# A change to a kernel

A Trainium2 kernel in raw Bass. Each change is traced through the code before it is run; then its result is given, and at the end why.

## The inputs

From the reference program:

~~~python
kernel_name = 'mk_adaln_d1_jaxref_r8_b87bcb'
_drawn_inputs = setup_inputs
def setup_inputs(seed: int=0):
    np.random.seed(seed)
    _w = jnp.asarray
    def _L0_attn_setup():
        import jax, jax.numpy as jnp
        import numpy as np
        NHEAD = 8
        ATTN_EPS = 1e-06
        LN_EPS = 1e-05
        def _layernorm(y, g, b):
            mu = jnp.mean(y, axis=-1, keepdims=True)
            var = jnp.var(y, axis=-1, keepdims=True)
            return (y - mu) * jax.lax.rsqrt(var + LN_EPS) * g + b
        key = jax.random.key(seed)
        ks = jax.random.split(key, 6)
        B, L, D = (2, 1024, 128)
        s = 1.0 / np.sqrt(D)
        return {'x': jax.random.normal(ks[0], (B, L, D), jnp.float32), 'Wq': jax.random.normal(ks[1], (D, D), jnp.float32) * s, 'Wm': jax.random.normal(ks[2], (D, D), jnp.float32) * s, 'W1': jax.random.normal(ks[3], (D, 2 * D), jnp.float32) * s, 'W2': jax.random.normal(ks[4], (2 * D, D), jnp.float32) * (1.0 / np.sqrt(2 * D)), 'g1': jnp.ones((D,), jnp.float32), 'b1': jnp.zeros((D,), jnp.float32), 'g2': jnp.ones((D,), jnp.float32), 'b2': jnp.zeros((D,), jnp.float32)}
    _L0_attn_in = _L0_attn_setup()
    def _L0_ffn_setup():
        import jax, jax.numpy as jnp
        import numpy as np
        key = jax.random.key(seed)
        k0, k1, k2, k3 = jax.random.split(key, 4)
        B, S, D, F, E = (8, 256, 128, 256, 8)
        x = jax.random.normal(k0, (B, S, D), dtype=jnp.float32)
        Wg = jax.random.normal(k1, (D, E), dtype=jnp.float32) * 0.02
        W1 = jax.random.normal(k2, (E, D, F), dtype=jnp.float32) * 0.02
        W2 = jax.random.normal(k3, (E, F, D), dtype=jnp.float32) * 0.02
        return {'x': x, 'Wg': Wg, 'W1': W1, 'W2': W2}
    _L0_ffn_in = _L0_ffn_setup()
    _L0_c = _w((lambda *s: np.random.randn(*s).astype(np.float32) * 0.05)(2, 128))
    _L0_wmod = _w((lambda *s: np.random.randn(*s).astype(np.float32) * 0.05)(128, 6 * 128) * 128 ** (-0.5))
    _d = {'L0_attn_x': _L0_attn_in['x'], 'L0_attn_Wq': _L0_attn_in['Wq'], 'L0_attn_Wm': _L0_attn_in['Wm'], 'L0_attn_W1': _L0_attn_in['W1'], 'L0_attn_W2': _L0_attn_in['W2'], 'L0_attn_g1': _L0_attn_in['g1'], 'L0_attn_b1': _L0_attn_in['b1'], 'L0_attn_g2': _L0_attn_in['g2'], 'L0_attn_b2': _L0_attn_in['b2'], 'L0_ffn_Wg': _L0_ffn_in['Wg'], 'L0_ffn_W1': _L0_ffn_in['W1'], 'L0_ffn_W2': _L0_ffn_in['W2'], 'L0_c': _L0_c, 'L0_wmod': _L0_wmod}
    _x0 = _d['L0_attn_x']
    _d['L0_attn_x'] = jax.random.normal(jax.random.fold_in(jax.random.key(seed), 1), (2, 2048, 128), dtype=_x0.dtype)
    del _x0
    return _d
def setup_inputs(seed=0):
    import zlib
    import numpy as np
    out = dict(_drawn_inputs(seed))
    spreads = {'L0_attn_g1': (1.0, 0.2),
     'L0_attn_b1': (0.0, 0.334),
     'L0_attn_g2': (1.0, 0.2),
     'L0_attn_b2': (0.0, 0.332)}
    factors = {'L0_ffn_Wg': 8.0, 'L0_ffn_W1': 8.0, 'L0_ffn_W2': 8.0}
    for name, (base, spread) in spreads.items():
        noise = np.random.default_rng([zlib.crc32(name.encode()), seed]).standard_normal(out[name].shape)
        drawn = base * np.exp(spread * noise) if base else spread * noise
        out[name] = jnp.asarray(drawn.astype(out[name].dtype))
    for name, factor in factors.items():
        out[name] = (out[name] * factor).astype(out[name].dtype)
    return out
~~~

## The kernel

This version passes the check below. Parts that the changes do not touch are left out, as marked.

~~~python
from contextlib import ExitStack
import concourse.bass as bass
from concourse import mybir
F32 = mybir.dt.float32
BF16 = mybir.dt.bfloat16
I32 = mybir.dt.int32
ALU = mybir.AluOpType
ACT = mybir.ActivationFunctionType
AX = mybir.AxisListType
P = 128
B, L, D = 2, 2048, 128
H, HD = 8, 16
E, F = 8, 256
CAP = B * L // E
TB = L // P
NT = B * TB
GT = 4
# ... lines 18 to 22 left out
BITS = 3
HALF = 15
ROUNDS = HALF // BITS
NC = 2 ** BITS
DV = 5
EARLY = 4
NI = NT + E - 1
R = 16
RO = 12
# ... lines 32 to 39 stand in the diff
            return ctx.enter_context(nc.psum_tensor(name, [P, 512], F32))
        def sem(name):
            return ctx.enter_context(nc.semaphore(name))
        x_sb = sb("x_sb", [P, NT, D])
# ... lines 44 to 48 left out
        wg = sb("wg", [P, E]); wmod_sb = sb("wmod_sb", [P, 6 * D]); cT = sb("cT", [P, B])
        rows = sb("rows", [P, 4, D])
        wmT = sb("wmT", [P, D])
        wmx = sb("wmx", [P, D + F])
# ... lines 53 to 63 stand in the diff
        gaR = sb("gaR", [P, B, D]); gbR = sb("gbR", [P, B, D]); sgn = sb("sgn", [P, B, D]); modr = sb("modr", [P, B, 5 * D])
        rA = sb("rA", [P, B, D]); rB = sb("rB", [P, B, D]); rC = sb("rC", [P, B, D]); rD = sb("rD", [P, B, D])
        cbR = sb("cbR", [P, B, D]); dgb = sb("dgb", [P, D])
# ... lines 67 to 70 left out
        gts = sb("gts", [P, B, P]); kvt = sb("kvt", [P, B, P]); mall = sb("mall", [P, B, D + F])
        z = sb("z", [P, 2, GT * H]); qp = sb("qp", [P, 2, W]); qT = sb("qT", [P, 2, W])
        hid = sb("hid", [P, 2, 2, W]); ssq = sb("ssq", [P, 2, 2 * GT]); yv = sb("yv", [P, 2, 2 * GT]); yr = sb("yr", [P, 2, 2 * GT])
# ... lines 74 to 87 stand in the diff
        inv = sb("inv", [P, 3, NI]); idf = sb("idf", [P, NT])
        gidx = sb("gidx", [P, NT], I32)
        flag = sb("flag", [P, NT]); wslot = sb("wslot", [P, NI])
        expf = sb("expf", [P, B, TB]); item = sb("item", [P, NT])
        endi = sb("endi", [P, E], I32); enext = sb("enext", [P, E]); eplus = sb("eplus", [P, E])
        eidf = sb("eidf", [P, NI]); eid = sb("eid", [P, NI], I32)
        tilf = sb("tilf", [P, NI]); tsl = sb("tsl", [P, NI], I32)
# ... lines 95 to 97 left out
        def take(name, width):
            at = used[name]
            used[name] = at + width
            return spaces[name][:, at:at + width]
# ... lines 102 to 113 left out
        junk = hT[:, :, :].rearrange("p a c -> p (a c)").bitcast(BF16).rearrange("p (n c) -> p n c", c=B * P)
# ... lines 115 to 117 left out
        pT, pF, pQ0, pQ1, pH0, pH1, pG, pL = (psum(n) for n in ("pT", "pF", "pQ0", "pQ1", "pH0", "pH1", "pG", "pL"))
        pQ, pH, pGL = (pQ0, pQ1), (pH0, pH1), (pG, pL)
        names = """ld_c ld_mod ld_attn ld_moe consts
            silu_exp silu_done mod_cols cols_ready mod_rows rows_read wmT_ready wmT_done wmw1_ready wmx_done qb_ready prep_done rows_done
            stats1 rs1 xn1 tx hT_done q_ready neg_done exp_done feat_done tf ft_done gt_done acc_done
# ... lines 123 to 129 stand in the diff
        S = {n: sem(n) for n in names}
        ld_x = [sem(f"ld_x{g}") for g in range(G)]
        gathered = [sem(f"gathered{k}") for k in range(R)]
        scattered = [sem(f"scattered{k}") for k in range(RO)]
        block = ctx.enter_context(nc.Block())
        def bgroup(t, g):
            return t[:, g * GT:(g + 1) * GT, :]
        def row4(r):
            return r.unsqueeze(1).to_broadcast([P, GT, D])
# ... lines 139 to 163 left out
        def _(gp):
            n = 0
            def link(ins):
                nonlocal n
                n += 1
                ins.then_inc(S["pool"], 1)
                gp.wait_ge(S["pool"], n)
            gp.memset(ident[:, :], 0.0)
            gp.memset(ones[:, :], 1.0)
            gp.memset(onesb[:, :], 1.0)
            gp.memset(same16[:, :], 1.0)
# ... lines 175 to 184 stand in the diff
            gp.affine_select(out=ident[:, :], in_=ident[:, :], compare_op=ALU.not_equal, fill=1.0, base=0,
# ... lines 186 to 191 stand in the diff
            gp.iota(eplus[:, :], pattern=[[1, E]], base=1, channel_multiplier=0, allow_small_or_imprecise_dtypes=True)
            gp.iota(iota[:, :], pattern=[[1, P]], base=0, channel_multiplier=0, allow_small_or_imprecise_dtypes=True)
            gp.iota(iotaj[:, :], pattern=[[1, NI]], base=0, channel_multiplier=0, allow_small_or_imprecise_dtypes=True)
            for b in range(B):
                gp.iota(val[:, 0, b * TB:(b + 1) * TB], pattern=[[0, TB]], base=b * L, channel_multiplier=TB,
# ... lines 197 to 209 stand in the diff
            def rs_a(g):
                gp.wait_ge(S["stats1"], g + 1)
                rsqrt(rs[:, g, :], mv[:, g, :, 1], ve[:, g, :], 1.0, LN_EPS, GT).then_inc(S["rs1"], 1)
# ... lines 213 to 225 left out
            def qprime(g):
# ... lines 227 to 230 left out
                gp.tensor_tensor(qp[:, g % 2, :].rearrange("p (t c) -> p t c", c=HD),
                                 bgroup(feat, g).rearrange("p t (h c) -> p (t h) c", c=HD),
                                 z[:, g % 2, :].unsqueeze(2).to_broadcast([P, GT * H, HD]), ALU.mult).then_inc(S["qp_done"], 1)
# ... lines 234 to 257 left out
            gp.wait_ge(S["keys"], 1)
# ... lines 259 to 262 left out
            for q in range(POOLQ, 4):
                for t in range(q * nq, (q + 1) * nq):
                    last = gp.tensor_scalar(ohlo[:, t, :], iota[:, :], lo[:, t:t + 1], None, ALU.is_equal)
                last.then_inc(S["lo_ready"], 1)
            gp.wait_ge(S["slots_done"], 1)
            gp.wait_ge(S["tab_done"], 16 * 2 * G)
            def gather(t):
                gp.indirect_dma_start(row[:, t % R, :], None, table[:, :], bass.IndirectOffsetOnAxis(gidx[:, t:t + 1], 0),
                                      bounds_check=B * L - 1, oob_is_err=False).then_inc(gathered[t % R], 16)
# ... lines 272 to 283 left out
        def _(act):
# ... lines 285 to 290 left out
            act.activation(ec[:, :], cT[:, :], ACT.Exp, scale=-1.0).then_inc(S["silu_exp"], 1)
            act.wait_ge(S["cols_ready"], 1)
            def a_hT(g):
# ... lines 294 to 297 left out
                act.activation(hT[:, g % 2, :], pT[:, :], ACT.Identity, bias=colm[:, 0, b:b + 1],
                               scale=colm[:, 1, b:b + 1]).then_inc(S["hT_done"], 1)
            def a_exp(g):
# ... lines 301 to 303 left out
                act.activation(ex[:, g % 2, :], pQ[g % 2][:, :], ACT.Relu, scale=-1.0).then_inc(S["neg_done"], 1)
                act.wait_ge(S["neg_done"], g + 1)
                act.activation(ex[:, g % 2, :], ex[:, g % 2, :], ACT.Exp, scale=-1.0).then_inc(S["exp_done"], 1)
            def a_ft(g):
                act.wait_ge(S["tf"], g + 1)
                act.copy(bgroup(feat, g), pF[:, :].rearrange("p (t d) -> p t d", d=D)).then_inc(S["ft_done"], 1)
            def a_gts(b):
                act.wait_ge(S["gt_done"], GB * (b + 1))
                act.copy(gts[:, b, :], pGL[b][:, 0:P]).then_inc(S["gts_done"], 1)
            def a_mall(b):
                act.wait_ge(S["mall_ready"], b + 1)
                act.copy(mall[:, b, :], pH1[:, 0:D + F]).then_inc(S["mall_done"], 1)
            for s in range(G + 3):
                if s < G:
                    a_hT(s)
                if s == 0:
                    act.wait_ge(S["mod_rows"], 1)
                    lv = pL[:, :].rearrange("p (b n) -> p b n", b=B)
                    for b in range(B):
                        act.copy(modr[:, b, 0:4 * D], pH[b][:, :])
                    act.activation(cbR[:, :, :], lv[:, :, 0:D], ACT.Identity, bias=ones[:, 0:1])
                    act.copy(modr[:, :, 4 * D:5 * D], lv[:, :, D:2 * D]).then_inc(S["rows_read"], 1)
# ... lines 326 to 333 left out
            def a_qT(g):
# ... lines 335 to 337 left out
                act.copy(qT[:, g % 2, :], pF[:, :]).then_inc(S["qT_done"], 1)
# ... lines 339 to 343 left out
            def a_square(g, k, ready, done):
# ... lines 345 to 347 left out
                for t in range(GT):
                    last = act.activation(sqj[:, g % 2, k * GT + t, :], pQ[k][:, t * D:(t + 1) * D], ACT.Square,
                                          accum_out=ssq[:, g % 2, k * GT + t:k * GT + t + 1])
                last.then_inc(S[done], 1)
            def a_h2(g):
# ... lines 353 to 356 left out
                act.activation(h2T[:, g % 2, :], pT[:, :], ACT.Identity, bias=colm[:, 2, b:b + 1],
                               scale=colm[:, 3, b:b + 1]).then_inc(S["h2_done"], 1)
# ... lines 359 to 370 left out
            act.wait_ge(S["lmax"], 1)
            act.activation(pe_[:, :, :, :].rearrange("p b e t -> p (b e t)"), m1[:, :, :, :].rearrange("p b e t -> p (b e t)"),
                           ACT.Exp).then_inc(S["exp2"], 1)
            for n in range(2 * ROUNDS):
                k = n // ROUNDS
                act.wait_ge(S["keys"], k + 1)
                if n:
                    act.wait_ge(S["digits"], 2 * n)
                keys = (khi, klo)[k]
                for j in range(DV, NC):
# ... lines 381 to 386 stand in the diff
            def a_w(i):
                e = act.value_load(eid[0:1, i:i + 1], min_val=0, max_val=E - 1)
                act.copy(wcur[:, i % RW:i % RW + 1, :], ew[:, bass.ds(e, 1), 0:F]).then_inc(S["w_done"], 1)
# ... lines 390 to 407 left out
        def _(te):
            te.wait_ge(S["consts"], 1)
            te.wait_ge(S["silu_done"], 1)
            te.wait_ge(S["ld_mod"], 16)
            for n, j in enumerate((0, 1, 3, 4)):
                mm = te.matmul(pG[:, 2 * n:2 * n + 2], wmod_sb[:, j * D:(j + 1) * D], siluT[:, :], start=True, stop=True)
            mm.then_inc(S["mod_cols"], 1)
            te.wait_ge(S["silu_done"], 2)
            def p_tx(g):
# ... lines 417 to 419 left out
                for t in range(GT):
                    mm = te.transpose(pT[:, t * P:(t + 1) * P], xn[:, g, t, :], ident[:, :])
                mm.then_inc(S["tx"], 1)
# ... lines 423 to 427 left out
            def p_tf(g):
# ... lines 429 to 431 left out
                for t in range(GT):
                    mm = te.transpose(pF[:, t * P:(t + 1) * P], featT[:, (g * GT + t) * P:(g * GT + t + 1) * P], ident[:, :])
                mm.then_inc(S["tf"], 1)
            def p_gt(g):
                b = g // GB
                te.wait_ge(S["ft_done"], g + 1)
                for t in range(GT):
                    mm = te.matmul(pGL[b][:, 0:P], xn[:, g, t, :], feat[:, g * GT + t, :],
                                   start=(g % GB == 0 and t == 0), stop=(g % GB == GB - 1 and t == GT - 1))
                mm.then_inc(S["gt_done"], 1)
# ... lines 442 to 451 left out
            for s in range(G + 3):
                if s < G:
                    p_tx(s)
                if s == 0:
# ... lines 456 to 459 left out
                    mm.then_inc(S["mod_rows"], 1)
# ... lines 461 to 470 left out
                if s == 5:
                    te.wait_ge(S["rows_read"], 1)
                    te.transpose(pH0[:, 0:P], wm[:, :], ident[:, :]).then_inc(S["wmT_ready"], 1)
                    for b in range(B):
                        mm = te.matmul(pH1[:, b * P:(b + 1) * P], saB[:, b, :], wq[:, :], start=True, stop=True)
                    mm.then_inc(S["qb_ready"], 1)
# ... lines 477 to 483 left out
            def p_den(g):
# ... lines 485 to 490 left out
                mm.then_inc(S["den_ready"], 1)
            def p_tq(g):
# ... lines 493 to 495 left out
                for t in range(GT):
                    mm = te.transpose(pF[:, t * P:(t + 1) * P], qp[:, g % 2, t * P:(t + 1) * P], ident[:, :])
                mm.then_inc(S["tq"], 1)
            def p_y1(g):
# ... lines 500 to 505 left out
                for t in range(GT):
                    mm = te.matmul(pQ0[:, t * D:(t + 1) * D], qT[:, g % 2, t * P:(t + 1) * P], mall[:, b, 0:D],
                                   start=True, stop=True)
                mm.then_inc(S["y1_ready"], 1)
# ... lines 510 to 514 left out
                for f in range(2):
                    mm = te.matmul(pH[f][:, :], mall[:, b, D + f * P:D + (f + 1) * P], qT[:, g % 2, :], start=True, stop=True)
                mm.then_inc(S["m1_ready"], 1)
            def p_y2(g):
# ... lines 519 to 522 left out
                for t in range(GT):
                    for f in range(2):
                        mm = te.matmul(pQ1[:, t * D:(t + 1) * D], hid[:, g % 2, f, t * P:(t + 1) * P], w2[:, f, :],
                                       start=(f == 0), stop=(f == 1))
                mm.then_inc(S["y2_ready"], 1)
            def p_tx3(g):
# ... lines 529 to 531 left out
                for t in range(GT):
                    mm = te.transpose(pT[:, t * P:(t + 1) * P], xn[:, g, t, :], ident[:, :])
                mm.then_inc(S["tx3"], 1)
            def p_lg(g):
                te.wait_ge(S["h2_done"], g + 1)
                for t in range(GT):
                    k = g * GT + t
                    mm = te.matmul(pL[:, k * E:(k + 1) * E], h2T[:, g % 2, t * P:(t + 1) * P], wg[:, :], start=True, stop=True)
                mm.then_inc(S["lg_ready"], 1)
# ... lines 541 to 555 left out
            te.wait_ge(S["probs"], 1)
            for b in range(B):
                mm = te.transpose(pT[:, b * P:(b + 1) * P], pr[:, b, :, :].rearrange("p e t -> p (e t)"), ident[:, :])
            mm.then_inc(S["prt_ready"], 1)
# ... lines 560 to 589 stand in the diff
                if q >= POOLQ:
                    te.wait_ge(S["lo_ready"], q - POOLQ + 1)
                mm = te.matmul(pG[:, 0:2 * NT], ohlo[:, t, :], ohi[:, t, :, :].rearrange("p v j -> p (v j)"),
                               start=(t == 0), stop=(t == NT - 1))
            mm.then_inc(S["inv_ready"], 1)
            def p_xt(t):
                te.wait_ge(gathered[t % R], 16 * (t // R + 1))
                te.transpose((pT, pF)[t % 2][:, 0:P], row[:, t % R, 0:D], ident[:, :]).then_inc(S["xt_ready"], 1)
            def p_up(i):
# ... lines 599 to 601 left out
                for f in range(2):
                    mm = te.matmul(pH[i % 2][:, f * P:(f + 1) * P], wcur[:, i % RW, f * P:(f + 1) * P],
                                   xt[:, bass.ds(k, 1), :], start=True, stop=True)
                mm.then_inc(S["up_ready"], 1)
            def p_down(i):
# ... lines 607 to 609 left out
                for f in range(2):
                    mm = te.matmul(pQ[i % 2][:, 0:D], eh[:, i % 2, f * P:(f + 1) * P], ew[:, bass.ds(e, 1), F + f * D:F + (f + 1) * D],
                                   start=(f == 0), stop=(f == 1))
                mm.then_inc(S["y_ready"], 1)
# ... lines 614 to 619 left out
            for t in range(NT):
                mm = te.matmul(pL[:, 0:3 * NI], ohlo[:, t, :], ohw[:, t, :, :].rearrange("p v j -> p (v j)"),
                               start=(t == 0), stop=(t == NT - 1))
            mm.then_inc(S["inv_ready"], 1)
# ... lines 624 to 630 left out
        def _(dve):
            n = 0
            def link(ins):
                nonlocal n
                n += 1
                ins.then_inc(S["dve"], 1)
                dve.wait_ge(S["dve"], n)
            def stats(g, ready):
                for t in range(GT):
                    last = dve.bn_stats(bn[:, g, t, :], x_sb[:, g * GT + t, :])
                link(last)
                for t in range(GT):
                    last = dve.bn_aggr(mv[:, g, t, :], bn[:, g, t, :])
                return last.then_inc(S[ready], 1)
            def normalise(g):
                for t in range(GT):
                    last = dve.tensor_scalar(xn[:, g, t, :], x_sb[:, g * GT + t, :], mv[:, g, t, 0:1],
                                             rs[:, g, t:t + 1], ALU.subtract, ALU.mult)
# ... lines 649 to 655 left out
            def v_feat(g):
                dve.wait_ge(S["exp_done"], g + 1)
                dve.scalar_tensor_tensor(featT[:, g * W:(g + 1) * W], pQ[g % 2][:, :], 0.0, ex[:, g % 2, :], ALU.max, ALU.add,
                                         accum_out=ksp[:, g:g + 1]).then_inc(S["feat_done"], 1)
            v_stats1(0)
            v_stats1(1)
            dve.wait_ge(S["consts"], 1)
# ... lines 663 to 671 left out
            last.then_inc(S["silu_done"], 1)
# ... lines 673 to 677 left out
            dve.tensor_scalar(saB[:, 1, :], ones[:, :], colm[:, 0, 1:2], None, ALU.mult).then_inc(S["cols_ready"], 1)
# ... lines 679 to 712 left out
            def prep_gb():
# ... lines 714 to 716 left out
                last.then_inc(S["rows_done"], 1)
                clamp(gbR[:, :, :], modr[:, :, 4 * D:5 * D])
                dve.tensor_tensor(dgb[:, :], gbR[:, 1, :], gbR[:, 0, :], ALU.subtract)
            def v_ksum(b):
# ... lines 721 to 723 left out
                dve.tensor_scalar(kdiag[:, b, :], ident[:, :], ksum[:, b:b + 1], None, ALU.mult).then_inc(S["ks_done"], 1)
            def v_kvt(b):
                dve.wait_ge(S["kv_ready"], b + 1)
                dve.tensor_tensor(kvt[:, b, :], pH0[:, 0:P], same16[:, :], ALU.mult).then_inc(S["kvt_done"], 1)
# ... lines 728 to 758 left out
            def v_u1(g):
                dve.wait_ge(S["sq1"], g + 1)
                dve.tensor_tensor(u1[:, g % 3], pQ0[:, :].rearrange("p (t d) -> p t d", d=D), row4(rB[:, g // GB, :]),
# ... lines 762 to 766 left out
            def v_x1(g):
                dve.wait_ge(S["yr_done"], g + 1)
                dve.wait_ge(S["acc_done"], g + 1)
                for u, n in ((u1[:, g % 3], 0), (u2[:, g % 2], GT)):
                    for t in range(GT):
                        x1 = x_sb[:, g * GT + t, :]
                        last = dve.scalar_tensor_tensor(x1, u[:, t, :], yr[:, g % 2, n + t:n + t + 1], x1, ALU.mult, ALU.add)
                    if n == 0:
                        link(last)
                last.then_inc(S["x1_done"], 1)
# ... lines 777 to 798 left out
            def flat(t):
                return t[:, :, :, :].rearrange("p b e t -> p (b e t)")
            def over_e(t, op, src):
                return dve.tensor_reduce(t, src.rearrange("p b e t -> p b t e"), AX.X, op)
            def b_et(t):
                return t[:, :, :].unsqueeze(2).to_broadcast([P, B, E, TB])
            def be_(t):
                return t[:, :, :].unsqueeze(3).to_broadcast([P, B, E, TB])
            dve.wait_ge(S["lg_ready"], G)
            lg = pL[:, 0:NT * E].rearrange("p (b t e) -> p b e t", b=B, e=E)
            link(over_e(mx[:, :, :], ALU.max, lg))
            for b in range(B):
                last = dve.tensor_tensor(m1[:, b], lg[:, b], mx[:, b, :].unsqueeze(1).to_broadcast([P, E, TB]), ALU.subtract)
            last.then_inc(S["lmax"], 1)
            dve.wait_ge(S["exp2"], 1)
            link(over_e(sm[:, :, :], ALU.add, pe_[:, :, :, :]))
            link(dve.reciprocal(sm[:, :, :], sm[:, :, :]))
# ... lines 816 to 904 stand in the diff
            dve.tensor_copy(hi[:, :], hii[:, :]).then_inc(S["slot_ready"], 1)
            dve.wait_ge(S["slot_ready"], 1)
            nq = NT // 4
            for q in range(4):
                ts = slice(q * nq, (q + 1) * nq)
                if q < POOLQ:
                    dve.tensor_tensor(ohlo[:, ts, :], iota[:, :].unsqueeze(1).to_broadcast([P, nq, P]),
                                      lo[:, ts].unsqueeze(2).to_broadcast([P, nq, P]), ALU.is_equal)
                link(dve.tensor_tensor(ohhi[:, ts, :], iotaj[:, 0:NT].unsqueeze(1).to_broadcast([P, nq, NT]),
                                       hi[:, ts].unsqueeze(2).to_broadcast([P, nq, NT]), ALU.is_equal))
                for v in range(2):
                    last = dve.tensor_tensor(ohi[:, ts, v, :], ohhi[:, ts, :],
# ... lines 917 to 923 stand in the diff
                                   enext[:, :].unsqueeze(1).to_broadcast([P, NI, E]), ALU.is_ge))
            link(dve.tensor_reduce(eidf[:, :], ecmp[:, :, :], AX.X, ALU.add))
            link(dve.tensor_scalar(eid[:, :], eidf[:, :], float(E - 1), None, ALU.min))
            link(dve.tensor_tensor(tilf[:, :], iotaj[:, :], eidf[:, :], ALU.subtract))
            link(dve.tensor_scalar(tsl[:, :], tilf[:, :], float(NT - 1), None, ALU.min))
            dve.tensor_scalar(tsl[:, :], tsl[:, :], R - 1, None, ALU.bitwise_and).then_inc(S["items_done"], 1)
            dve.wait_ge(S["items_done"], 1)
            dve.wait_ge(S["inv_ready"], 1)
            link(dve.tensor_copy(inv[:, 0:2, 0:NT], pG[:, 0:2 * NT].rearrange("p (v j) -> p v j", v=2)))
# ... lines 933 to 940 stand in the diff
            link(dve.tensor_tensor(ohit[:, :, :], iotaj[:, :].unsqueeze(1).to_broadcast([P, NT, NI]),
                                   item[:, :].unsqueeze(2).to_broadcast([P, NT, NI]), ALU.is_equal))
            for v in range(3):
                last = dve.tensor_tensor(ohw[:, :, v, :], ohit[:, :, :], val[:, 2 + v, :].unsqueeze(2).to_broadcast([P, NT, NI]),
                                         ALU.mult)
            last.then_inc(S["ohw_ready"], 1)
# ... lines 947 to 949 left out
            link(dve.tensor_copy(inv[:, :, :].rearrange("p v j -> p (v j)"), pL[:, 0:3 * NI]))
# ... lines 951 to 969 left out
            for k in range(2):
                dve.memset(dig[:, k:k + 1], 0.0).then_inc(S["y_free"], 1)
# ... lines 972 to 979 left out
def kernel(**inputs):
# ... lines 981 to 990 left out
    table = nc.dram_tensor("table_dram", (B * L, 2 * D), F32, kind="Internal").ap()
    out = nc.dram_tensor("out_dram", (B, L, D), F32, kind="ExternalOutput").ap()
# ... lines 993 to 995 left out
~~~

## The check

Each version is built for the chip and then run in the instruction-level simulator with its race detector on. The run must end, and the outputs must be finite and agree with the reference within bounds. A version can fail by a data race, a semaphore race, a deadlock, NaN or inf, wrong values, a read of memory that it has not written, or a refusal by the build. The simulator fills memory that was never written with NaN and refuses most reads of bytes that still belong to an earlier tile. The race detector takes semaphore waits and drains, with what follows from them, as order. Queue order serves between TensorE's matmuls and transposes, except in the row-tile case below; on another engine it does not order a compute instruction's write after an earlier compute instruction's read, whatever the distance. It also counts as data races, when nothing orders them, two engines on one PSUM bank and 32-partition quadrant, reads included; two matmuls from different row tiles of one tiling mode into one bank and quadrant; and two Pool instructions in which different Q7 cores both read or both write the same 16 partitions, the cores being counted from each operand's start partition. A wait on an engine's compute instruction covers its earlier compute instructions. Most reads of SBUF or PSUM bytes last written under another tensor's name are refused, padding included.

## Change 1, to the kernel above

~~~diff
--- before.py
+++ after.py
@@ -32,8 +32,12 @@
 RW = 4
 LAG = E - 1
 POOLQ = 3
+LOW = 1 << HALF
+BIG = 8193
+TINY = 2.0 ** -120
 def build(nc, x, Wq, Wm, W1, W2, g1, b1, g2, b2, Wg, EW1, EW2, c, wmod, table, out):
     with ExitStack() as ctx:
+        ctx.enter_context(nc.allow_low_precision(reason="sums kept in bf16 are whole numbers up to 256, which it holds exactly"))
         def sb(name, shape, dt=F32):
             return ctx.enter_context(nc.sbuf_tensor(name, shape, dt))
         def psum(name):
@@ -53,11 +57,13 @@
         wqm = sb("wqm", [P, B, D])
         qbias = sb("qbias", [P, B, D])
         ident = sb("ident", [P, P]); ones = sb("ones", [P, P]); same16 = sb("same16", [P, P])
-        before = sb("before", [P, P], BF16); onesb = sb("onesb", [P, P], BF16)
-        neghalf = sb("neghalf", [P, 8]); steps = sb("steps", [P, ROUNDS + 1]); jc = sb("jc", [P, NC])
-        half16 = sb("half16", [P, P]); c16 = sb("c16", [P, NC - DV]); iota = sb("iota", [P, P], BF16)
+        before = sb("before", [P, P], BF16); bmo = sb("bmo", [P, P], BF16); onesb = sb("onesb", [P, P], BF16)
+        neghalf = sb("neghalf", [P, 8]); srow = sb("srow", [P, 2, ROUNDS, NC]); jst = sb("jst", [P, 2, ROUNDS, NC])
+        jc = sb("jc", [P, NC])
+        same16b = sb("same16b", [P, P], BF16); fill = sb("fill", [P, NC - 1], BF16); shift = sb("shift", [P, 2, B * E], BF16)
+        blockE = sb("blockE", [P, B * E], BF16); rev = sb("rev", [P, B, E, TB], BF16); iota = sb("iota", [P, P], BF16)
         iotaj = sb("iotaj", [P, NI])
-        eidx = sb("eidx", [P, E]); segmask = sb("segmask", [P, NT * E])
+        eidx = sb("eidx", [P, E]); segmask = sb("segmask", [P, NT * E], BF16)
         ec = sb("ec", [P, B]); siluT = sb("siluT", [P, B]); siluB = sb("siluB", [P, B, P])
         colm = sb("colm", [P, 4, B])
         saB = sb("saB", [P, B, P])
@@ -74,14 +80,15 @@
         u1 = sb("u1", [P, 3, GT, D]); u2 = sb("u2", [P, 2, GT, D]); t2 = sb("t2", [P, GT, D]); t1 = sb("t1", [P, GT, D])
         sqj = sb("sqj", [P, 2, 2 * GT, D], BF16)
         mx = sb("mx", [P, B, TB]); pr = sb("pr", [P, B, E, TB]); pe_ = sb("pe_", [P, B, E, TB]); sm = sb("sm", [P, B, TB])
-        prT = sb("prT", [P, B * P]); khi = sb("khi", [P, B * P]); ki = sb("ki", [P, B * P], I32); klo = sb("klo", [P, B * P])
-        cur = sb("cur", [P, 2, NC]); pre = sb("pre", [P, NC]); cnt = sb("cnt", [P, NC]); dig = sb("dig", [P, NC - 1])
-        thr0 = sb("thr0", [P, 1])
-        digit = sb("digit", [P, 1]); thi = sb("thi", [P, 2], I32); thd = sb("thd", [P, P]); thr = sb("thr", [P, P])
-        gt_b = sb("gt_b", [P, B, E, TB], BF16); eq = sb("eq", [P, B, E, TB]); scan = sb("scan", [P, B, E, TB])
-        rsum = sb("rsum", [P, B, E], BF16); base = sb("base", [P, B, E]); cgt = sb("cgt", [P, E])
-        sel = sb("sel", [P, B, E, TB]); m1 = sb("m1", [P, B, E, TB]); m2 = sb("m2", [P, B, E, TB]); anys = sb("anys", [P, B, TB])
-        tot = sb("tot", [P, E]); toti = sb("toti", [P, E], I32); ntile = sb("ntile", [P, E]); tend = sb("tend", [P, E])
+        prT = sb("prT", [P, B * P]); khi = sb("khi", [P, B * P]); ki = sb("ki", [P, 2, B * P], I32); klo = sb("klo", [P, B * P])
+        cur = sb("cur", [P, 2, NC]); pre = sb("pre", [P, NC]); cnt = sb("cnt", [P, NC], BF16); dig = sb("dig", [P, NC - 1])
+        over = sb("over", [P, 1]); sover = sb("sover", [P, 1], BF16)
+        digit = sb("digit", [P, 1]); thi = sb("thi", [P, 2], I32);
+        gt_b = sb("gt_b", [P, B, E, TB], BF16); eq = sb("eq", [P, B, E, TB], BF16); scan = sb("scan", [P, B, E, TB], BF16)
+        csum = sb("csum", [P, E * B], BF16); prc = sb("prc", [P, B, E, TB])
+        sel = sb("sel", [P, B, E, TB]); m1 = sb("m1", [P, B, E, TB]); m2 = sb("m2", [P, B, E, TB])
+        oh = sb("oh", [P, E, B, TB], BF16); rank = sb("rank", [P, E, B, TB], BF16); place = sb("place", [P, E, B, TB]); cand = sb("cand", [P, B, E, TB], BF16); first = sb("first", [P, B, TB], BF16)
+        wt = sb("wt", [P, NT]); tend = sb("tend", [P, E])
         posi = sb("posi", [P, NT], I32); loi = sb("loi", [P, NT], I32); hii = sb("hii", [P, NT], I32)
         lo = sb("lo", [P, NT]); hi = sb("hi", [P, NT])
         val = sb("val", [P, 5, NT], BF16)
@@ -123,7 +130,7 @@
             ks_done gts_done kv_ready kvt_done mall_ready mall_done
             den_ready z_done qp_done tq qT_done y1_ready m1_ready relu0 relu1 y2_ready sq1 sq2 u1_done u2_done yr_done x1_done
             stats3 rs3 xn3 tx3 h2_done lg_ready
-            lmax exp2 probs prt_ready counts totals keys diagT thr_ready gt_ready cgt_ready rsum_ready base_ready
+            lmax exp2 probs prt_ready counts totals keys low_ready klo_ready over_ready sover_ready thr_bits thr_ready rsum_ready base_ready
             tab_done h2t_done acounts
             rank_ready rbase_ready slot_ready lo_ready hi_ready inv_ready ohw_ready slots_done items_done
             w_done xt_ready xt_done up_ready eh_done y_ready y_free gsel_done o_done digits dve pool""".split()
@@ -175,10 +182,15 @@
             gp.memset(before[:, :], 1.0)
             gp.memset(neghalf[:, :], -0.5)
             gp.memset(segmask[:, :], 1.0)
-            gp.memset(half16[:, :], -0.5)
-            gp.memset(c16[:, :], float(NT // 2))
-            for k in range(ROUNDS + 1):
-                gp.memset(steps[:, k:k + 1], float(NC) ** (ROUNDS - 1 - k))
+            gp.memset(same16b[:, :], 1.0)
+            gp.memset(bmo[:, :], 0.0)
+            gp.memset(blockE[:, :], -0.5)
+            gp.memset(fill[:, 0:DV - 1], 0.0)
+            gp.memset(fill[:, DV - 1:NC - 1], 4.0)
+            gp.memset(shift[:, 0, :], (BIG - CAP - 1 + 16 * P) / P)
+            gp.memset(shift[:, 1, :], -1.0 / P)
+            for e in range(E):
+                gp.memset(rev[:, :, e, :], float(E - e))
             for k in range(NC):
                 gp.memset(jc[:, k:k + 1], float(k))
             link(gp.memset(rowm[:, 0:1], 0.0))
@@ -186,6 +198,13 @@
                              pattern=[[-1, P]], channel_multiplier=1)
             gp.affine_select(out=before[:, :], in_=before[:, :], compare_op=ALU.is_gt, fill=0.0, base=0,
                              pattern=[[1, P]], channel_multiplier=-1)
+            gp.affine_select(out=bmo[:, :], in_=bmo[:, :], compare_op=ALU.is_gt, fill=-1.0, base=0,
+                             pattern=[[1, P]], channel_multiplier=-1)
+            for bb in range(B):
+                link(gp.affine_select(out=blockE[:, bb * E:(bb + 1) * E], in_=blockE[:, bb * E:(bb + 1) * E], compare_op=ALU.is_ge, fill=0.0,
+                                      base=0, pattern=[[-HD, E]], channel_multiplier=1))
+                gp.affine_select(out=blockE[:, bb * E:(bb + 1) * E], in_=blockE[:, bb * E:(bb + 1) * E], compare_op=ALU.is_ge, fill=0.0,
+                                 base=HD - 1, pattern=[[HD, E]], channel_multiplier=-1)
             gp.affine_select(out=segmask[:, :], in_=segmask[:, :], compare_op=ALU.not_equal, fill=0.0, base=0,
                              pattern=[[0, B * E], [1, TB]], channel_multiplier=0)
             gp.iota(eidx[:, :], pattern=[[1, E]], base=0, channel_multiplier=0, allow_small_or_imprecise_dtypes=True)
@@ -197,13 +216,21 @@
                         allow_small_or_imprecise_dtypes=True)
                 gp.iota(val[:, 1, b * TB:(b + 1) * TB], pattern=[[1, TB]], base=0, channel_multiplier=0,
                         allow_small_or_imprecise_dtypes=True)
-            for m in (half16, same16):
+            for m in (same16b, same16):
                 blocks = m[:, :].rearrange("p (h c) -> p h c", c=HD)
                 link(gp.affine_select(out=blocks, in_=blocks, compare_op=ALU.is_ge, fill=0.0, base=0,
                                       pattern=[[-HD, H], [0, HD]], channel_multiplier=1))
                 last = gp.affine_select(out=blocks, in_=blocks, compare_op=ALU.is_ge, fill=0.0, base=HD - 1,
                                         pattern=[[HD, H], [0, HD]], channel_multiplier=-1)
             last.then_inc(S["consts"], 1)
+            for k, unit in enumerate((LOW, 1)):
+                for r in range(ROUNDS):
+                    step = float(NC ** (ROUNDS - 1 - r) * unit)
+                    gp.memset(srow[:, k, r, :], step)
+                    gp.tensor_scalar(jst[:, k, r, :], jc[:, :], step, 0.0, ALU.mult, ALU.add)
+            gp.tensor_scalar(cur[:, 0, :], jc[:, :], float(NC ** (ROUNDS - 1) * LOW), -0.5 * LOW, ALU.mult, ALU.add)
+            gp.tensor_scalar(cur[:, 1, :], jc[:, :], float(NC ** (ROUNDS - 1)), 0.5 * LOW - 0.5, ALU.mult, ALU.add)\
+              .then_inc(S["consts"], 1)
             def rsqrt(dst, src, tmp, scale, eps, width):
                 link(gp.tensor_scalar(tmp, src, scale, eps, ALU.mult, ALU.add))
                 return gp.tensor_tensor(dst, tmp, neghalf[:, 0:width], ALU.pow)
@@ -381,6 +408,12 @@
                     last = act.activation(junk[:, j, :], keys[:, :], ACT.Sign, bias=cur[:, k, j:j + 1], scale=-1.0,
                                           accum_out=cnt[:, j:j + 1])
                 last.then_inc(S["acounts"], 1)
+                if n == 0:
+                    act.wait_ge(S["low_ready"], 1)
+                    act.copy(klo[:, :], ki[:, 1, :]).then_inc(S["klo_ready"], 1)
+            act.wait_ge(S["over_ready"], 1)
+            act.activation(junk[:, 0, :], klo[:, :], ACT.Sign, bias=over[:, 0:1], scale=-1.0, accum_out=sover[:, 0:1])\
+               .then_inc(S["sover_ready"], 1)
             def a_xt(t):
                 act.wait_ge(S["xt_ready"], t + 1)
                 act.copy(xt[:, t % R, :], (pT, pF)[t % 2][:, 0:P]).then_inc(S["xt_done"], 1)
@@ -560,30 +593,30 @@
             for n in range(2 * ROUNDS):
                 if n:
                     te.wait_ge(S["digits"], 2 * n)
-                te.matmul(pG[:, DV - 1:NC - 1], ones[:, :], c16[:, :], start=True, stop=False, skip_group_check=True)
+                te.matmul(pG[:, 0:NC - 1], onesb[:, :], fill[:, :], start=True, stop=False, skip_group_check=True)
                 te.wait_ge(S["acounts"], n + 1)
-                te.matmul(pG[:, DV - 1:NC - 1], half16[:, :], cnt[:, DV:NC], start=False, stop=True, skip_group_check=True)
                 te.wait_ge(S["counts"], n + 1)
-                te.matmul(pG[:, 0:DV - 1], same16[:, :], cnt[:, 1:DV], start=True, stop=True,
+                te.matmul(pG[:, 0:NC - 1], same16b[:, :], cnt[:, 1:NC], start=False, stop=True,
                           skip_group_check=True).then_inc(S["totals"], 1)
-            te.wait_ge(S["diagT"], 1)
-            te.matmul(pG[:, 0:P], ones[:, :], thd[:, :], start=True, stop=True).then_inc(S["thr_ready"], 1)
-            te.wait_ge(S["gt_ready"], 1)
-            te.matmul(pF[:, 0:B * P], onesb[:, :], gt_b[:, :, :, :].rearrange("p b e t -> p (b e t)"),
-                      start=True, stop=True).then_inc(S["cgt_ready"], 1)
+            te.matmul(pL[:, 0:B * E], onesb[:, :], shift[:, 0, :], start=True, stop=False, skip_group_check=True)
+            te.wait_ge(S["thr_bits"], 1)
+            te.matmul(pG[:, 0:E], thi[:, 0:1].bitcast(F32).to_broadcast([P, P]), ident[:, 0:P:HD], start=True, stop=True)\
+              .then_inc(S["thr_ready"], 1)
+            te.wait_ge(S["sover_ready"], 1)
+            te.matmul(pL[:, 0:B * E], sover[:, 0:1].to_broadcast([P, P]), blockE[:, :], start=False, stop=False, skip_group_check=True)
             te.wait_ge(S["rsum_ready"], 1)
-            te.matmul(pL[:, 0:B * E], before[:, :], rsum[:, :, :].rearrange("p b e -> p (b e)"), start=True, stop=False,
+            te.matmul(pL[:, 0:B * E], before[:, :], scan[:, :, :, TB - 1].rearrange("p b e -> p (b e)"), start=False, stop=False,
                       skip_group_check=True)
-            te.matmul(pL[:, E:2 * E], onesb[:, :], rsum[:, 0, :], start=False, stop=True,
+            te.matmul(pL[:, E:2 * E], onesb[:, :], scan[:, 0, :, TB - 1], start=False, stop=True,
                       skip_group_check=True).then_inc(S["base_ready"], 1)
+            te.matmul(pF[:, 0:B * E], onesb[:, :], shift[:, 1, :], start=True, stop=False, skip_group_check=True)
             te.wait_ge(S["rank_ready"], 1)
-            te.matmul(pL[:, 0:B * E], before[:, :], rsum[:, :, :].rearrange("p b e -> p (b e)"), start=True, stop=False,
+            te.matmul(pF[:, 0:B * E], bmo[:, :], rank[:, :, :, TB - 1].rearrange("p e b -> p (e b)"), start=False, stop=False,
                       skip_group_check=True)
-            te.matmul(pL[:, E:2 * E], onesb[:, :], rsum[:, 0, :], start=False, stop=True, skip_group_check=True)
-            for b in range(B):
-                mm = te.matmul(pL[:, 2 * E:3 * E], onesb[:, :], rsum[:, b, :], start=(b == 0), stop=(b == B - 1),
-                               skip_group_check=True)
-            mm.then_inc(S["rbase_ready"], 1)
+            te.matmul(pF[:, 0:B * E], onesb[:, :], csum[:, :], start=False, stop=True,
+                      skip_group_check=True).then_inc(S["rbase_ready"], 1)
+            te.matmul(pF[:, B * E:(B + 1) * E], onesb[:, :], csum[:, B - 1:B * E:B], start=True, stop=True,
+                      skip_group_check=True).then_inc(S["rbase_ready"], 1)
             for t in range(NT):
                 q = t // (NT // 4)
                 te.wait_ge(S["hi_ready"], q + 1)
@@ -816,89 +849,73 @@
             for b in range(B):
                 last = dve.tensor_tensor(pr[:, b], pe_[:, b], sm[:, b, :].unsqueeze(1).to_broadcast([P, E, TB]), ALU.mult)
             last.then_inc(S["probs"], 1)
+            dve.wait_ge(S["probs"], 1)
+            dve.tensor_scalar(flat(prc), flat(pr), 2.0 ** -100, None, ALU.max)
             dve.wait_ge(S["prt_ready"], 1)
-            link(dve.tensor_copy(prT[:, :], pT[:, 0:B * P]))
-            bits = prT[:, :].bitcast(I32)
-            link(dve.tensor_scalar(ki[:, :], bits, HALF, None, ALU.logical_shift_right))
-            link(dve.tensor_copy(khi[:, :], ki[:, :]))
-            link(dve.tensor_scalar(ki[:, :], bits, (1 << HALF) - 1, None, ALU.bitwise_and))
-            link(dve.tensor_copy(klo[:, :], ki[:, :]))
+            bits = pT[:, 0:B * P].bitcast(I32)
+            link(dve.tensor_scalar(ki[:, 0, :], bits, ((1 << 30) - 1) & -LOW, None, ALU.bitwise_and))
+            dve.wait_ge(S["consts"], 2)
+            dve.tensor_copy(khi[:, :], ki[:, 0, :]).then_inc(S["keys"], 1)
+            dve.wait_ge(S["keys"], 1)
             def search(keys, k):
-                dve.tensor_scalar(cur[:, k, :], jc[:, :], steps[:, 0:1], -0.5, ALU.mult, ALU.add).then_inc(S["keys"], 1)
-                dve.wait_ge(S["keys"], k + 1)
                 for r in range(ROUNDS):
                     n = k * ROUNDS + r
-                    if n:
-                        dve.wait_ge(S["totals"], n)
                     for j in range(1, DV):
-                        last = dve.tensor_scalar(junk[:, j, :], keys, cur[:, k, j:j + 1], None, ALU.is_ge, ALU.add,
+                        last = dve.tensor_scalar(junk[:, j, :], keys, cur[:, k, j:j + 1], None, ALU.is_lt, ALU.add,
                                                  accum_out=cnt[:, j:j + 1])
                     last.then_inc(S["counts"], 1)
-                    dve.scalar_tensor_tensor(pre[:, :], jc[:, :], steps[:, r + 1:r + 2],
-                                             cur[:, k, 0:1].to_broadcast([P, NC]), ALU.mult, ALU.add)
+                    if r + 1 < ROUNDS:
+                        dve.tensor_scalar(pre[:, :], jst[:, k, r + 1, :], cur[:, k, 0:1], None, ALU.add)
+                    else:
+                        dve.tensor_copy(pre[:, 0:1], cur[:, k, 0:1])
+                    if n == 0:
+                        dve.tensor_scalar(ki[:, 1, :], bits, LOW - 1, None, ALU.bitwise_and).then_inc(S["low_ready"], 1)
                     dve.wait_ge(S["totals"], n + 1)
-                    dve.tensor_scalar(dig[:, :], pG[:, 0:NC - 1], CAP - 0.5, None, ALU.is_ge, ALU.add,
-                                      accum_out=digit[:, :]).then_inc(S["digits"], 1)
+                    dve.scalar_tensor_tensor(dig[:, :], pG[:, 0:NC - 1], (B * L - CAP) + 0.5, srow[:, k, r, 0:NC - 1], ALU.is_lt, ALU.mult,
+                                             accum_out=digit[:, :]).then_inc(S["digits"], 1)
                     dve.wait_ge(S["digits"], 2 * n + 1)
-                    dve.scalar_tensor_tensor(cur[:, k, :], digit[:, 0:1].to_broadcast([P, NC]),
-                                             steps[:, r:r + 1], pre[:, :], ALU.mult, ALU.add).then_inc(S["digits"], 1)
+                    wide = NC if r + 1 < ROUNDS else 1
+                    dve.tensor_scalar(cur[:, k, 0:wide], pre[:, 0:wide], digit[:, 0:1], None, ALU.add).then_inc(S["digits"], 1)
                     dve.wait_ge(S["digits"], 2 * n + 2)
             search(khi[:, :], 0)
-            link(dve.tensor_scalar(thr0[:, :], cur[:, 0, 0:1], 0.5, None, ALU.add))
-            link(dve.tensor_scalar(khi[:, :], khi[:, :], thr0[:, 0:1], 65536.0, ALU.subtract, ALU.mult))
-            link(dve.tensor_tensor(klo[:, :], khi[:, :], klo[:, :], ALU.add))
+            dve.tensor_scalar(thi[:, 0:1], cur[:, 0, 0:1], 0.5 * LOW, None, ALU.add)
+            dve.wait_ge(S["klo_ready"], 1)
+            dve.scalar_tensor_tensor(klo[:, :], khi[:, :], cur[:, 0, 0:1], klo[:, :], ALU.subtract, ALU.add).then_inc(S["keys"], 1)
+            dve.wait_ge(S["keys"], 2)
             search(klo[:, :], 1)
-            link(dve.tensor_scalar(thi[:, :], cur[:, :, 0], 0.5, None, ALU.add))
-            link(dve.tensor_scalar(thi[:, 0:1], thi[:, 0:1], HALF, None, ALU.logical_shift_left))
-            link(dve.tensor_tensor(thi[:, 0:1], thi[:, 0:1], thi[:, 1:2], ALU.bitwise_or))
-            dve.tensor_scalar(thd[:, :], ident[:, :], thi[:, 0:1].bitcast(F32), None, ALU.mult).then_inc(S["diagT"], 1)
+            link(dve.tensor_scalar(thi[:, 1:2], cur[:, 1, 0:1], 0.5 - 0.5 * LOW, None, ALU.add))
+            dve.tensor_tensor(thi[:, 0:1], thi[:, 0:1], thi[:, 1:2], ALU.bitwise_or).then_inc(S["thr_bits"], 1)
+            dve.tensor_scalar(over[:, :], cur[:, 1, 0:1], 1.0, None, ALU.add).then_inc(S["over_ready"], 1)
+            def flat_e(t):
+                return t[:, :, :, :].rearrange("p e b t -> p (e b t)")
+            def psum_e(at):
+                return at.unsqueeze(1).unsqueeze(3).to_broadcast([P, B, E, TB])
+            def psum_be(at):
+                return at.rearrange("p (b e) -> p b e", b=B).unsqueeze(3).to_broadcast([P, B, E, TB])
             dve.wait_ge(S["thr_ready"], 1)
-            link(dve.tensor_copy(thr[:, :], pG[:, 0:P]))
-            tb = thr[:, :].unsqueeze(1).to_broadcast([P, B, P])
-            pf = pr[:, :, :, :].rearrange("p b e t -> p b (e t)")
-            dve.tensor_tensor(gt_b[:, :, :, :].rearrange("p b e t -> p b (e t)"), pf, tb, ALU.is_gt).then_inc(S["gt_ready"], 1)
-            link(dve.tensor_tensor(eq[:, :, :, :].rearrange("p b e t -> p b (e t)"), pf, tb, ALU.is_equal))
-            link(dve.tensor_tensor_scan(flat(scan), segmask[:, :], flat(eq), 0.0, ALU.mult, ALU.add))
-            dve.tensor_copy(rsum[:, :, :], scan[:, :, :, TB - 1]).then_inc(S["rsum_ready"], 1)
-            dve.wait_ge(S["rsum_ready"], 1)
-            link(dve.tensor_tensor(flat(scan), flat(scan), flat(eq), ALU.subtract))
-            dve.wait_ge(S["cgt_ready"], 1)
-            link(dve.tensor_reduce(base[:, :, :], pF[:, 0:B * P].rearrange("p (b e t) -> p b e t", b=B, e=E), AX.X, ALU.add))
-            link(dve.tensor_tensor(cgt[:, :], base[:, 0, :], base[:, 1, :], ALU.add))
+            link(dve.tensor_tensor(eq[:, :, :, :], pr[:, :, :, :], psum_e(pG[:, 0:E]), ALU.is_equal))
+            dve.tensor_tensor_scan(flat(scan), segmask[:, :], flat(eq), 0.0, ALU.mult, ALU.add).then_inc(S["rsum_ready"], 1)
+            link(dve.tensor_tensor(gt_b[:, :, :, :], pr[:, :, :, :], psum_e(pG[:, 0:E]), ALU.is_gt))
+            link(dve.scalar_tensor_tensor(flat(m1), flat(gt_b), 2.0, flat(eq), ALU.mult, ALU.add))
+            link(dve.scalar_tensor_tensor(flat(m2), flat(m1), float(BIG), flat(scan), ALU.mult, ALU.subtract))
             dve.wait_ge(S["base_ready"], 1)
-            link(dve.tensor_tensor(base[:, :, :], pL[:, 0:B * E].rearrange("p (b e) -> p b e", b=B),
-                                   cgt[:, :].unsqueeze(1).to_broadcast([P, B, E]), ALU.add))
-            link(dve.tensor_tensor(m1[:, :, :, :], scan[:, :, :, :], be_(base), ALU.add))
-            link(dve.scalar_tensor_tensor(flat(m2), flat(m1), CAP - 0.5, flat(eq), ALU.is_lt, ALU.mult))
-            link(dve.tensor_tensor(flat(sel), flat(m2), flat(gt_b), ALU.add))
-            link(over_e(anys[:, :, :], ALU.max, sel[:, :, :, :]))
-            for b in range(B):
-                last = dve.scalar_tensor_tensor(m1[:, b], sel[:, b], 1.0, anys[:, b, :].unsqueeze(1).to_broadcast([P, E, TB]),
-                                                ALU.subtract, ALU.mult)
-            link(last)
-            link(dve.scalar_tensor_tensor(flat(m1), flat(m1), 2.0, flat(pr), ALU.mult, ALU.add))
+            link(dve.tensor_tensor(sel[:, :, :, :], psum_be(pL[:, 0:B * E]), m2[:, :, :, :], ALU.is_lt))
+            link(dve.scalar_tensor_tensor(flat(m1), flat(sel), TINY, flat(prc), ALU.max, ALU.mult))
             link(over_e(mx[:, :, :], ALU.max, m1[:, :, :, :]))
-            link(dve.tensor_tensor(m2[:, :, :, :], m1[:, :, :, :], b_et(mx), ALU.is_lt))
-            for b in range(B):
-                last = dve.scalar_tensor_tensor(m2[:, b], m2[:, b], float(E), eidx[:, :].unsqueeze(2).to_broadcast([P, E, TB]),
-                                                ALU.mult, ALU.add)
-            link(last)
-            link(over_e(expf[:, :, :], ALU.min, m2[:, :, :, :]))
-            link(dve.tensor_tensor(m1[:, :, :, :], m2[:, :, :, :], b_et(expf), ALU.is_equal))
-            oh = m1
-            link(dve.tensor_tensor_scan(flat(scan), segmask[:, :], flat(oh), 0.0, ALU.mult, ALU.add))
-            dve.tensor_copy(rsum[:, :, :], scan[:, :, :, TB - 1]).then_inc(S["rank_ready"], 1)
-            wt = mx[:, :, :].rearrange("p b t -> p (b t)")
+            link(dve.tensor_tensor(cand[:, :, :, :], m1[:, :, :, :], b_et(mx), ALU.is_ge))
+            link(dve.tensor_tensor(flat(cand), flat(cand), flat(rev), ALU.mult))
+            link(over_e(first[:, :, :], ALU.max, cand[:, :, :, :]))
+            link(dve.tensor_tensor(oh[:, :, :, :].rearrange("p e b t -> p b e t"), cand[:, :, :, :], b_et(first), ALU.is_equal))
+            link(dve.tensor_tensor_scan(flat_e(rank), segmask[:, :], flat_e(oh), 0.0, ALU.mult, ALU.add))
+            dve.tensor_tensor_scan(csum[:, :], onesb[:, 0:B * E], flat_e(rank)[:, TB - 1:NT * E:TB], 0.0, ALU.mult, ALU.add)\
+               .then_inc(S["rank_ready"], 1)
+            dve.tensor_scalar(expf[:, :, :], first[:, :, :], -1.0, float(E), ALU.mult, ALU.add)
             dve.wait_ge(S["rbase_ready"], 1)
-            link(dve.tensor_copy(tot[:, :], pL[:, 2 * E:3 * E]))
-            link(dve.tensor_tensor_scan(tend[:, :], ones[:, 0:E], tot[:, :], 0.0, ALU.mult, ALU.add))
-            link(dve.tensor_tensor(tot[:, :], tend[:, :], tot[:, :], ALU.subtract))
-            link(dve.tensor_tensor(base[:, :, :], pL[:, 0:B * E].rearrange("p (b e) -> p b e", b=B),
-                                   tot[:, :].unsqueeze(1).to_broadcast([P, B, E]), ALU.add))
-            link(dve.tensor_tensor(m2[:, :, :, :], scan[:, :, :, :], be_(base), ALU.add))
-            link(dve.tensor_tensor(flat(m2), flat(m2), flat(oh), ALU.mult))
-            link(over_e(sm[:, :, :], ALU.add, m2[:, :, :, :]))
-            link(dve.tensor_scalar(posi[:, :], sm[:, :, :].rearrange("p b t -> p (b t)"), -1.0, None, ALU.add))
+            link(dve.tensor_tensor(flat_e(place).rearrange("p (s t) -> p s t", t=TB), flat_e(rank).rearrange("p (s t) -> p s t", t=TB),
+                                   pF[:, 0:B * E].unsqueeze(2).to_broadcast([P, B * E, TB]), ALU.add))
+            link(dve.tensor_tensor(flat_e(place), flat_e(place), flat_e(oh), ALU.mult))
+            link(dve.tensor_reduce(posi[:, :].rearrange("p (b t) -> p b t", b=B), place[:, :, :, :].rearrange("p e b t -> p b t e"),
+                                   AX.X, ALU.add))
             dve.tensor_scalar(loi[:, :], posi[:, :], P - 1, None, ALU.bitwise_and)
             link(dve.tensor_scalar(hii[:, :], posi[:, :], 7, None, ALU.logical_shift_right))
             dve.tensor_copy(lo[:, :], loi[:, :])
@@ -917,7 +934,8 @@
                                              val[:, v, ts].unsqueeze(2).to_broadcast([P, nq, NT]), ALU.mult)
                 last.then_inc(S["hi_ready"], 1)
             dve.tensor_tensor(item[:, :], hi[:, :], expf[:, :, :].rearrange("p b t -> p (b t)"), ALU.add)
-            link(dve.tensor_copy(endi[:, :], tend[:, :]))
+            dve.wait_ge(S["rbase_ready"], 2)
+            link(dve.tensor_scalar(endi[:, :], pF[:, B * E:(B + 1) * E], 0.5, None, ALU.add))
             link(dve.tensor_scalar(endi[:, :], endi[:, :], 7, None, ALU.logical_shift_right))
             link(dve.tensor_tensor(enext[:, :], endi[:, :], eplus[:, :], ALU.add))
             link(dve.tensor_tensor(ecmp[:, :, :], iotaj[:, :].unsqueeze(2).to_broadcast([P, NI, E]),
@@ -933,8 +951,11 @@
             link(dve.tensor_tensor(idf[:, :], inv[:, 0, 0:NT], inv[:, 1, 0:NT], ALU.add))
             dve.tensor_copy(gidx[:, :], idf[:, :]).then_inc(S["slots_done"], 1)
             dve.tensor_scalar(flag[:, :], idf[:, :], float(L), None, ALU.is_ge)
-            link(dve.tensor_copy(val[:, 2, :], wt))
-            link(dve.tensor_tensor(lo[:, :], wt, val[:, 2, :], ALU.subtract))
+            mxf = mx[:, :, :].rearrange("p b t -> p (b t)")
+            link(dve.scalar_tensor_tensor(wt[:, :], mxf, 2.0 ** -110, mxf, ALU.is_lt, ALU.mult))
+            link(dve.scalar_tensor_tensor(wt[:, :], wt[:, :], 1.0 / TINY, mxf, ALU.mult, ALU.add))
+            link(dve.tensor_copy(val[:, 2, :], wt[:, :]))
+            link(dve.tensor_tensor(lo[:, :], wt[:, :], val[:, 2, :], ALU.subtract))
             link(dve.tensor_copy(val[:, 3, :], lo[:, :]))
             link(dve.tensor_tensor(hi[:, :], lo[:, :], val[:, 3, :], ALU.subtract))
             link(dve.tensor_copy(val[:, 4, :], hi[:, :]))
~~~

### Trace

1. The hunks in order.
 - Constants LOW = 32768, BIG = 8193 and TINY, plus an `allow_low_precision` scope.
 - Tensors: new `bmo`, `srow`, `jst`, `same16b`, `fill`, `shift`, `blockE`, `rev`. `cnt`, `eq`, `scan`, `segmask` become BF16, and `ki` gets two planes.
 - More new tensors: `over`, `sover`, `csum`, `prc`, `oh`, `rank`, `place`, `cand`, `first`, `wt`.
 - Semaphores: `low_ready klo_ready over_ready sover_ready thr_bits` come; `diagT gt_ready cgt_ready` go.
 - Pool: memsets and selects for the new constants, a second `consts` increment, and `cur` initialised on Pool.
 - ScalarE: a `klo` copy at n = 0 and a Sign pass into `sover`.
 - TensorE: one count group in `pG[:, 0:7]`, threshold in `pG[:, 0:8]`, selection base in `pL[:, 0:16]`, rank base in `pF[:, 0:16]`, ends in `pF[:, 16:24]`. `rbase_ready` is now incremented twice.
 - VectorE: bit split from `pT`, search, selection, rank, `place`, `posi`; `endi` from `pF[:, 16:24]`; `wt` from `mx`.

2. Pool constants. Is any select run before its memset has landed? The memsets of `bmo`, `blockE`, `same16b` and `jc` precede `link(gp.memset(rowm[:, 0:1], 0.0))`, whose wait covers earlier Pool instructions. The two selects on one `blockE` slice are separated by `link`. `jst` reads `jc` after that link. All operands start at partition 0, so each core keeps its own partitions. `srow`, `jst` and `cur` precede the second `consts` increment, and `dve.wait_ge(S["consts"], 2)` stands before the `keys` increment that ScalarE waits on. Closed.

3. Do the counts fit the new threshold? CAP = 512 and B*L = 4096. VectorE columns give lt per 16-partition block. ScalarE columns give Sign(cur − key), which sums to 2·lt − 4096; `fill` adds 4·128 = 512, giving 2·lt − 3584. Against 3584.5, the first test is lt ≤ 3584, and the second 2·lt < 7168.5 is also lt ≤ 3584. Per-partition sums are whole numbers of magnitude at most 256, even ones for Sign, so BF16 holds them.

4. Search values. `khi` is a multiple of 2^15 below 2^30, and `cur` starts at j·2^27 − 16384, a multiple of 2^14; both are exact in fp32. At round 0, `pre` is `jst[:, 0, 1, :]` plus cur[0], and `digit` sums true columns times `srow` (taking the accumulator as a sum, as `ksp` in `v_feat` uses it). The last round updates only column 0. For k = 1, keys equal to the high threshold become klo + 16384, lower ones are at most 16383 and higher ones at least 49152. Candidates run from 16383.5 to 49150.5, so rounding of far keys cannot change a comparison. `thi[:, 1:2]` is cur − 16383.5, the low bits. Correct.

5. Ordering in the search at n = 0, 5 and 9.
 - TensorE waits `digits` 2n before overwriting `pG`, then `acounts` and `counts` n + 1.
 - VectorE waits `totals` n + 1 before reading `pG`, so `cnt` is free before the next round.
 - At n = 0 ScalarE increments `acounts` and then waits `low_ready`. VectorE increments that before its `totals` wait, so there is no cycle.
 - `klo_ready` is waited before `klo` is rewritten, and `keys` 2 is waited by ScalarE at n = 5.
 - ScalarE writes `junk` 5 to 7, later 0; VectorE writes 1 to 4.

 Closed.

6. Threshold and selection. Broadcasting `thi` as stationary against `ident[:, 0:P:HD]` gives the threshold of block e in column e on every partition. `shift[:, 0]` contributes 9728. `sover` is 256 − 2·gt per partition, and with −0.5 over a block it contributes gt − 2048. The base is 7680 + gt plus earlier equals. `m2` is 8193 − scan for an equal element, so selection means gt + before + scan < 513, the 512 limit. A greater element gives 16386 − scan, above any base. `pL` is read only after `base_ready`, and TensorE's next printed write to `pL` is the `ohw` product, which consumes data made from that read. Each VectorE instruction here has at most one PSUM tensor input.

7. Selection ties and rank values. `oh` picks the smallest index through `rev` = 8 − e. `bmo` is −1 where m ≤ k, so `pF[:, 0:16]` is −1 − (own-group counts at partitions ≥ m) + inclusive prefix totals. Adding the inclusive `rank` gives a zero-based position. `csum` has 16 entries of at most 32. `csum[:, B - 1:B * E:B]` picks the b = 1 entries, the inclusive ends. The arithmetic is right.

8. Rank handshake. TensorE issues, with no wait between:
 `te.matmul(pF[:, 0:B * E], onesb[:, :], csum[:, :], start=False, stop=True, ...).then_inc(S["rbase_ready"], 1)`
 `te.matmul(pF[:, B * E:(B + 1) * E], onesb[:, :], csum[:, B - 1:B * E:B], start=True, stop=True, ...).then_inc(S["rbase_ready"], 1)`
 VectorE does `dve.wait_ge(S["rbase_ready"], 1)` and then the `place` add, which reads `pF[:, 0:B * E]`. The wait for 2 comes only before `endi`, much later. Can VectorE read `pF` while TensorE writes it? `psum` makes `[P, 512]` F32, 2 KiB per partition, exactly one bank. Columns 0:16 and 16:24 are in that bank, and both accesses span all 128 partitions, so every quadrant is shared.

9. Does anything order the pair? The value 1 comes from the first of the two matmuls; a wait on it covers earlier TensorE instructions, not the later one. The later matmul waits for nothing from VectorE after `rank_ready`, which precedes the read. VectorE's `rbase_ready` 2 wait follows the read. Neither direction has an edge. Disjoint columns do not help: the Trainium skill's PSUM page says a TensorE write and a VectorE read of one bank and quadrant collide even at disjoint columns. The check counts that as a data race. The `start=True` itself is harmless to the finished sums, since it clears bits and not data.

10. Remaining places. `expf` is written unlinked but links follow before `item` reads it. `endi` adds 0.5 before conversion to an integer, harmless under truncation; a round-to-even conversion still keeps multiples and odd values within one, where a tie on an odd end of 128k + 127 could move a tile count. That depends on conversion behaviour and data, so it is only a possibility. `wt` restores unselected tiny maxima by 1/TINY, with links throughout. No wait names a removed semaphore in the printed lines, and `mx` stays unwritten until `wt` reads it in those lines.

11. Weighing. Counts, thresholds, ranks and the new cross-engine handshakes of the search hold. The fault met first is the unordered pair on `pF`: TensorE's second write for the ends against VectorE's `place` read after `rbase_ready` 1. It is missing order on every schedule, not a chance of timing. The forecast is a data race through a PSUM bank conflict, ahead of any effect on values.

Verdict before the run: it fails with a data race (chance of passing: 6 in 100).

### Result

The version failed with a data race.

~~~text
PsumBankConflict: PSUM bank conflict (core 0): DVE READ(pF) and the earlier PE WRITE(pF) both use PSUM bank 1, partitions 0-31, and nothing orders them: the earlier instruction is PE instruction #393 and engine DVE is only synchronized with PE instructions through #392.
Prior Instruction I-2347 :  PE Matmult out=[dt.float32@pF_set+16:[[512, 128], [1, 8]]] in=[dt.bfloat16@csum_set+1:[[16, 128], [2, 8]], dt.bfloat16@onesb_set:[[128, 128], [1, 128]]] start_tensor_calc=True stop_tensor_calc=True tile_size=(128, 128) tile_position=(0, 0)  update:S[rbase_ready]++1
Current Instruction I-4990 : DVE TensorTensor wait:S[rbase_ready]>=1 out=[dt.float32@place_set:[[256, 128], [1, 256]]] in=[dt.bfloat16@rank_set:[[256, 128], [1, 256]], dt.float32@pF_set:[[512, 128], [1, 16], [0, 16]]] op=AluOpType.add  update:S[dve]++1
~~~

## Trying a fix

Steps 8 and 9 found this fault. PE #393 is the ends matmul (I-2347, pF columns 16 to 23). I-4990 is the `place` add, synchronized only through #392 by `rbase_ready` 1. The repair must count both increments before the read; waiting for 2 does so.

~~~diff
--- before.py
+++ after.py
@@ -911,5 +911,5 @@
                .then_inc(S["rank_ready"], 1)
             dve.tensor_scalar(expf[:, :, :], first[:, :, :], -1.0, float(E), ALU.mult, ALU.add)
-            dve.wait_ge(S["rbase_ready"], 1)
+            dve.wait_ge(S["rbase_ready"], 2)
             link(dve.tensor_tensor(flat_e(place).rearrange("p (s t) -> p s t", t=TB), flat_e(rank).rearrange("p (s t) -> p s t", t=TB),
                                    pF[:, 0:B * E].unsqueeze(2).to_broadcast([P, B * E, TB]), ALU.add))
~~~

Both increments come from TensorE matmuls that wait for nothing beyond `rank_ready`, so the wait for 2 is reached without a cycle and covers both writes to `pF`. The later wait for 2 becomes redundant. The next printed `pF` writes, in `p_xt`, follow the gathers and so `slots_done`. The remaining risk is a hidden value fault, such as the 0.5 added before `endi`, or a race in a left-out line; neither looks likely. Chance of passing: 85 in 100.

The patched version passed the check.

The pass confirms that waiting for both increments removes the race; the patched version was not run on a chip. This cures the fault and gives up the overlap of the `place` add with the ends product. The try's "must count both increments" is too strong: one `rbase_ready` increment, left only on the ends matmul, with both VectorE waits set to 1, would give the same order. That form is untried.

## Why change 1 failed

The deciding rule, that two engines on one PSUM bank and quadrant need an order, is stated by the check and by the Trainium skill's PSUM page. Before the change, the rank matmuls ended in a single `rbase_ready` increment on the last of them, so the wait for 1 covered them all.

A run on a chip could go wrong too (not tried): that page measures TensorE writes against VectorE reads colliding even at disjoint columns, with error status 1004 and mostly wrong reads. Whether the 8-column write overlaps the read is a matter of timing.

The trace in hindsight. The trace reached the reported pair by the right cause, and steps 8 and 9 decided it. Recounted, other numbers hold: 4 · 128 = 512 for `fill`, 9728 = 8193 − 512 − 1 + 2048 for `shift`, a base of 7680 + gt plus earlier equals, and candidates from 16383.5 to 49150.5. Step 6 spoke of `pL` by its printed lines alone, with lines left out. The doubt in step 10 over `endi` adding 0.5 stays in the patched version, so the pass shows it harmless for this run only; it does not settle how a chip converts a tie.

To carry over. When an early semaphore value is split off so that another engine can start reading PSUM, check that every later matmul that writes the same 2 KiB bank in a quadrant of the read, even in other columns, is either covered by the value that the reader waits for or made to wait for the read.
